# Row-register loads in the expert pair ring, and ordering of the slot-counter reset between routing waves

A Trainium2 kernel in raw Bass, reviewed for correctness before it was run.

## The reference

~~~python
import numpy as np
import jax
import jax.numpy as jnp
def _softmax(x, axis=-1):
    return jax.nn.softmax(x, axis=axis)
def _gelu(x):
    return jax.nn.gelu(x, approximate=True)
def _silu(x):
    return jax.nn.silu(x)
def _sigmoid(x):
    return jax.nn.sigmoid(x)
def _layernorm(x, axis=-1, eps=1e-05):
    m = jnp.mean(x, axis=axis, keepdims=True)
    v = jnp.var(x, axis=axis, keepdims=True)
    return (x - m) / jnp.sqrt(v + eps)
def _scatter_add(tgt, idx, src, axis=0):
    return tgt.at[idx].add(src)
def _segment_sum(src, seg, n):
    return jax.ops.segment_sum(src, seg, n)
kernel_name = 'mk_seq_postln_d1_jaxref_r4_4b3da6'
def setup_inputs(seed: int=0):
    np.random.seed(seed)
    _w = jnp.asarray
    def _L0_attn_setup():
        import jax, jax.numpy as jnp
        import numpy as np
        EMBED = 256
        HEADS = 16
        HDIM = EMBED // HEADS
        B, S = (4, 1024)
        key = jax.random.key(seed)
        ks = jax.random.split(key, 11)
        scale = 1.0 / np.sqrt(EMBED)
        def lin(k):
            return jax.random.uniform(k, (EMBED, EMBED), jnp.float32, -scale, scale)
        def bias(k):
            return jax.random.uniform(k, (EMBED,), jnp.float32, -scale, scale)
        return {'x': jax.random.normal(ks[0], (B, S, EMBED), jnp.float32), 'Wq': lin(ks[1]), 'bq': bias(ks[2]), 'Wk': lin(ks[3]), 'bk': bias(ks[4]), 'Wv': lin(ks[5]), 'bv': bias(ks[6]), 'Wg': lin(ks[7]), 'bg': bias(ks[8]), 'Wo': lin(ks[9]), 'bo': bias(ks[10])}
    _L0_attn_in = _L0_attn_setup()
    def _L0_ffn_setup():
        import jax, jax.numpy as jnp
        import numpy as np
        from jax import lax
        DIM = 256
        N_EXPERTS = 16
        TOPK = 4
        N_GROUPS = 4
        TOPK_GROUPS = 2
        ROUTE_SCALE = 1.0
        INTER = 128
        SHARED_INTER = 2 * INTER
        def _gate(x, gate_w):
            T = x.shape[0]
            logits = x @ gate_w.T
            scores = jax.nn.softmax(logits.astype(jnp.float32), axis=-1)
            original_scores = scores
            g = scores.reshape(T, N_GROUPS, N_EXPERTS // N_GROUPS)
            group_scores = g.max(axis=-1)
            _, gidx = lax.top_k(group_scores, TOPK_GROUPS)
            gmask = jnp.zeros_like(group_scores).at[jnp.arange(T)[:, None], gidx].set(1.0)
            masked = (g * gmask[..., None]).reshape(T, N_EXPERTS)
            _, indices = lax.top_k(masked, TOPK)
            weights = jnp.take_along_axis(original_scores, indices, axis=1)
            weights = weights * ROUTE_SCALE
            return (weights.astype(x.dtype), indices)
        key = jax.random.key(seed)
        ks = jax.random.split(key, 8)
        s = lambda fan_in: 1.0 / np.sqrt(fan_in)
        return {'x': jax.random.normal(ks[0], (2, 256, DIM), dtype=jnp.float32), 'gate_w': jax.random.normal(ks[1], (N_EXPERTS, DIM), dtype=jnp.float32) * s(DIM), 'w1': jax.random.normal(ks[2], (N_EXPERTS, DIM, INTER), dtype=jnp.float32) * s(DIM), 'w2': jax.random.normal(ks[3], (N_EXPERTS, INTER, DIM), dtype=jnp.float32) * s(INTER), 'w3': jax.random.normal(ks[4], (N_EXPERTS, DIM, INTER), dtype=jnp.float32) * s(DIM), 'ws1': jax.random.normal(ks[5], (DIM, SHARED_INTER), dtype=jnp.float32) * s(DIM), 'ws2': jax.random.normal(ks[6], (SHARED_INTER, DIM), dtype=jnp.float32) * s(SHARED_INTER), 'ws3': jax.random.normal(ks[7], (DIM, SHARED_INTER), dtype=jnp.float32) * s(DIM)}
    _L0_ffn_in = _L0_ffn_setup()
    _d = {'L0_attn_x': _L0_attn_in['x'], 'L0_attn_Wq': _L0_attn_in['Wq'], 'L0_attn_bq': _L0_attn_in['bq'], 'L0_attn_Wk': _L0_attn_in['Wk'], 'L0_attn_bk': _L0_attn_in['bk'], 'L0_attn_Wv': _L0_attn_in['Wv'], 'L0_attn_bv': _L0_attn_in['bv'], 'L0_attn_Wg': _L0_attn_in['Wg'], 'L0_attn_bg': _L0_attn_in['bg'], 'L0_attn_Wo': _L0_attn_in['Wo'], 'L0_attn_bo': _L0_attn_in['bo'], 'L0_ffn_gate_w': _L0_ffn_in['gate_w'], 'L0_ffn_w1': _L0_ffn_in['w1'], 'L0_ffn_w2': _L0_ffn_in['w2'], 'L0_ffn_w3': _L0_ffn_in['w3'], 'L0_ffn_ws1': _L0_ffn_in['ws1'], 'L0_ffn_ws2': _L0_ffn_in['ws2'], 'L0_ffn_ws3': _L0_ffn_in['ws3']}
    _x0 = _d['L0_attn_x']
    _d['L0_attn_x'] = jax.random.normal(jax.random.fold_in(jax.random.key(seed), 1), (8, 512, 256), dtype=_x0.dtype)
    del _x0
    return _d
def reference(L0_attn_x, L0_attn_Wq, L0_attn_bq, L0_attn_Wk, L0_attn_bk, L0_attn_Wv, L0_attn_bv, L0_attn_Wg, L0_attn_bg, L0_attn_Wo, L0_attn_bo, L0_ffn_gate_w, L0_ffn_w1, L0_ffn_w2, L0_ffn_w3, L0_ffn_ws1, L0_ffn_ws2, L0_ffn_ws3):
    def _L0_attn_ref(x, Wq, bq, Wk, bk, Wv, bv, Wg, bg, Wo, bo):
        import jax, jax.numpy as jnp
        import numpy as np
        EMBED = 256
        HEADS = 16
        HDIM = EMBED // HEADS
        B, S = (4, 1024)
        b, s, _ = x.shape
        def split_heads(t):
            return t.reshape(b, s, HEADS, HDIM).transpose(0, 2, 1, 3)
        q = split_heads(x @ Wq + bq)
        k = split_heads(x @ Wk + bk)
        v = split_heads(x @ Wv + bv)
        q = jax.nn.elu(q) + 1.0
        k = jax.nn.elu(k) + 1.0
        kv = jnp.einsum('bhsd,bhse->bhde', k, v)
        attn = jnp.einsum('bhsd,bhde->bhse', q, kv)
        attn = attn.transpose(0, 2, 1, 3).reshape(b, s, EMBED)
        gate = jax.nn.sigmoid(x @ Wg + bg)
        out = gate * attn @ Wo + bo
        return out
    def _L0_ffn_ref(x, gate_w, w1, w2, w3, ws1, ws2, ws3):
        import jax, jax.numpy as jnp
        import numpy as np
        from jax import lax
        DIM = 256
        N_EXPERTS = 16
        TOPK = 4
        N_GROUPS = 4
        TOPK_GROUPS = 2
        ROUTE_SCALE = 1.0
        INTER = 128
        SHARED_INTER = 2 * INTER
        def _gate(x, gate_w):
            T = x.shape[0]
            logits = x @ gate_w.T
            scores = jax.nn.softmax(logits.astype(jnp.float32), axis=-1)
            original_scores = scores
            g = scores.reshape(T, N_GROUPS, N_EXPERTS // N_GROUPS)
            group_scores = g.max(axis=-1)
            _, gidx = lax.top_k(group_scores, TOPK_GROUPS)
            gmask = jnp.zeros_like(group_scores).at[jnp.arange(T)[:, None], gidx].set(1.0)
            masked = (g * gmask[..., None]).reshape(T, N_EXPERTS)
            _, indices = lax.top_k(masked, TOPK)
            weights = jnp.take_along_axis(original_scores, indices, axis=1)
            weights = weights * ROUTE_SCALE
            return (weights.astype(x.dtype), indices)
        shape = x.shape
        xt = x.reshape(-1, DIM)
        T = xt.shape[0]
        weights, indices = _gate(xt, gate_w)
        c = jnp.zeros((T, N_EXPERTS), dtype=xt.dtype)
        c = c.at[jnp.arange(T)[:, None], indices].add(weights)
        h1 = jnp.einsum('td,edi->tei', xt, w1)
        h3 = jnp.einsum('td,edi->tei', xt, w3)
        a = jax.nn.silu(h1) * h3
        y = jnp.einsum('tei,eid,te->td', a, w2, c)
        z = jax.nn.silu(xt @ ws1) * (xt @ ws3) @ ws2
        return (y + z).reshape(shape)
    x = L0_attn_x
    x = _layernorm(x + _L0_attn_ref(x, L0_attn_Wq, L0_attn_bq, L0_attn_Wk, L0_attn_bk, L0_attn_Wv, L0_attn_bv, L0_attn_Wg, L0_attn_bg, L0_attn_Wo, L0_attn_bo), axis=-1)
    x = _layernorm(x + _L0_ffn_ref(x, L0_ffn_gate_w, L0_ffn_w1, L0_ffn_w2, L0_ffn_w3, L0_ffn_ws1, L0_ffn_ws2, L0_ffn_ws3), axis=-1)
    return x
_drawn_inputs = setup_inputs
def setup_inputs(seed=0):
    import zlib
    import numpy as np
    out = dict(_drawn_inputs(seed))
    spreads = {}
    factors = {'L0_attn_bq': 5.237, 'L0_attn_bk': 6.473, 'L0_attn_bo': 64.0}
    for name, (base, spread) in spreads.items():
        noise = np.random.default_rng([zlib.crc32(name.encode()), seed]).standard_normal(out[name].shape)
        drawn = base * np.exp(spread * noise) if base else spread * noise
        out[name] = jnp.asarray(drawn.astype(out[name].dtype))
    for name, factor in factors.items():
        out[name] = (out[name] * factor).astype(out[name].dtype)
    return out
~~~

## The kernel before

This version failed with a data race:

~~~text
RaceCondition: Single-core race (core 0)
WRITE(next_slot) without proper synchronization with prior op READ(next_slot) which is DVE instruction #314, but this WRITE is only synchronized with DVE instructions through #313.
Prior Instruction I-4380 : DVE TensorScalarPtr out=[dt.int32@fill_row_set:[[32, 1], [1, 16]]] in=[dt.float32@next_slot_set:[[16, 1], [1, 16]], 1] op0=AluOpType.subtract reverse0=False op1=AluOpType.bypass reverse1=False apply_transpose=False is_tensor_scalar_addr=False is_scalar_tensor_tensor=False is_tensor_tensor_scan=False negate_second_output=False  update:S[fill_rows_ready]++1
Current Instruction I-4382 : DVE TensorCopy wait:S[plan_step]>=1 out=[dt.float32@next_slot_set:[[16, 128], [1, 16]]] in=[dt.float32@plan_sb_set+440:[[456, 128], [1, 16]]] 
~~~

Parts that the change does not touch are left out, as marked.

~~~python
from contextlib import ExitStack
import concourse.bass as bass
from concourse import mybir
F32 = mybir.dt.float32
HI = mybir.dt.float16
LO = mybir.dt.bfloat16
U32 = mybir.dt.uint32
I32 = mybir.dt.int32
ALU = mybir.AluOpType
ACT = mybir.ActivationFunctionType
AX_X = mybir.AxisListType.X
P = 128
PLAN_STEPS = 8
LN_EPS = 1e-5
HDIM = 16
GROUPS = 4
TOP_GROUPS = 2
TOP_K = 4
TAKEN = -1.0
FILLER = -2.0
GATING_STEPS = 15
SLOT_STEPS = 3
def attention_and_experts(nc: bass.Bass, x, Wq, bq, Wk, bk, Wv, bv, Wg, bg, Wo, bo,
                          gate_w, w1, w2, w3, ws1, ws2, ws3, plan_consts, out):
    NB, S, D = x.shape
    KC = D // P
    TT = S // P
    E, _, INTER = w1.shape
    SHARED = ws1.shape[1] // INTER
    NCH = SHARED + E
    PAIRS = NCH // 2
    WAVES = 2
    WB = NB // WAVES
    WT = WB * TT
    NPAIR = WT * TOP_K // 2 + E
    PAIR = 2 * P
    MOST = WB * S // PAIR
    REGION = (MOST + 1) * PAIR
    SPARE = NPAIR - WT * TOP_K // 2
    SLOTS = E * REGION + SPARE * PAIR
    RING = 4
    GROUPS_OF_PAIRS = NPAIR // RING
    EARLY = WB - 1
    PLAN_GROUPS = 7
    FILL_ROWS = 512
    FILLS = SPARE * PAIR // FILL_ROWS
    FILLED = 16 * (FILLS + E)
    assert (P, KC, TT, E, INTER, SHARED) == (128, 2, 4, 16, 128, 2) and NPAIR == RING * GROUPS_OF_PAIRS
    assert NB == 8 and WAVES == 2 and PAIRS == 9 and S == 512 and GROUPS_OF_PAIRS == 2 * WB + 4
    assert SPARE * PAIR == FILLS * FILL_ROWS and FILLS == 8
    W13 = 2 * KC * INTER
    WCOLS = W13 + D
    EG = E // GROUPS
    xs_dram = [nc.dram_tensor(f"expert_in{w}", (SLOTS, D), F32, kind="Internal").ap() for w in range(WAVES)]
    ys_dram = [nc.dram_tensor(f"expert_out{w}", (SLOTS, D), F32, kind="Internal").ap() for w in range(WAVES)]
    with ExitStack() as ctx:
        def sb(name, shape, dt=F32):
            return ctx.enter_context(nc.sbuf_tensor(name, shape, dt))
        def bank(name):
            return ctx.enter_context(nc.psum_tensor(name, [P, 512], F32))
        def sem(name):
            return ctx.enter_context(nc.semaphore(name))
# ... lines 63 to 75 left out
        zeros = wa_flat[:, 0:FILL_ROWS * D // P]
        end_zeros = wa_flat[:, 0:PAIR * D // P].rearrange("p (t d) -> p t d", d=D)
        ident = sb("ident", [P, P])
        head_mask = sb("head_mask", [P, KC, P])
# ... lines 80 to 116 left out
        c_all = sb("c_all", [P, NB, TT, E])
        plan_sb = sb("plan_sb", [P, P + E * E + MOST + NPAIR + E])
        before_f = plan_sb[:, 0:P]
        up_to_e = plan_sb[:, P:P + E * E].rearrange("p (e f) -> p e f", e=E)
        starts = plan_sb[:, P + E * E:P + E * E + MOST]
        pair_no = plan_sb[:, P + E * E + MOST:P + E * E + MOST + NPAIR]
        region_start = plan_sb[:, P + E * E + MOST + NPAIR:]
        before = sb("before", [P, P], HI)
        ones = sb("ones", [P, P], HI)
# ... lines 126 to 135 left out
        c_of_slot = sb("c_of_slot", [P, NB * TT, TOP_K])
        pair_expert_f = sb("pair_expert_f", [1, NPAIR])
        pair_row_f = sb("pair_row_f", [1, NPAIR])
        pair_chunk = sb("pair_chunk", [1, WAVES * NPAIR, 1], I32)
        pair_row = sb("pair_row", [1, WAVES * NPAIR, 1], I32)
        fill_row = sb("fill_row", [1, WAVES * E, 1], I32)
        a_hi = [sb(f"a_hi{i}", [P, S], HI) for i in range(2)]
# ... lines 143 to 154 left out
        a_lo += [wa_lo[:, 0, i * S:(i + 1) * S] for i in range(2)]
        aT_hi = [wa_hi[:, 1, i * PAIR:(i + 1) * PAIR] for i in range(2)]
        aT_lo = [wa_lo[:, 1, i * PAIR:(i + 1) * PAIR] for i in range(2)]
        s_act = x_in[:, :, :].rearrange(flat)[:, 0:S]
        a_act = x_in[:, :, :].rearrange(flat)[:, S:2 * S]
# ... lines 160 to 167 left out
        stage_loaded, out_stored = sem("stage_loaded"), sem("out_stored")
        zeros_ready = sem("zeros_ready")
        zero_filled = [sem(f"zero_filled{w}") for w in range(WAVES)]
        fill_rows_ready, rows_ready = sem("fill_rows_ready"), sem("rows_ready")
        prefixed, slots_step = sem("prefixed"), sem("slots_step")
        dispatched = [sem(f"dispatched{b}") for b in range(NB)]
        xs_loaded = [sem(f"xs_loaded{r}") for r in range(RING)]
        ys_stored = [sem(f"ys_stored{r}") for r in range(RING)]
        y_gathered = [sem(f"y_gathered{i}") for i in range(RING)]
        const_step, const_ready = sem("const_step"), sem("const_ready")
        wa_hi_ready, wa_lo_ready = sem("wa_hi_ready"), sem("wa_lo_ready")
        gw_transposed, gw_hi_ready, gw_lo_ready = sem("gw_transposed"), sem("gw_hi_ready"), sem("gw_lo_ready")
        we_hi_ready, we_lo_ready = sem("we_hi_ready"), sem("we_lo_ready")
        x_transposed, xt_hi_ready, xt_lo_ready = sem("x_transposed"), sem("xt_hi_ready"), sem("xt_lo_ready")
        kv_projected, kv_biased = sem("kv_projected"), sem("kv_biased")
        k_min_ready, k_exp_ready, k_ready = sem("k_min_ready"), sem("k_exp_ready"), sem("k_ready")
        q_projected = sem("q_projected")
        q_exp_ready, q_ready = sem("q_exp_ready"), sem("q_ready")
        g_projected, gate_ready = sem("g_projected"), sem("gate_ready")
        kv_summed, kv_heads_ready = sem("kv_summed"), sem("kv_heads_ready")
        attended, gated_ready = sem("attended"), sem("gated_ready")
        wo_projected, x_biased, residual_ready = sem("wo_projected"), sem("x_biased"), sem("residual_ready")
        bn_ready, mv_ready, var_eps_ready, rstd_ready = sem("bn_ready"), sem("mv_ready"), sem("var_eps_ready"), sem("rstd_ready")
        x1_ready, x1_transposed, x1_kept = sem("x1_ready"), sem("x1_transposed"), sem("x1_kept")
        x1t_hi_ready, x1t_lo_ready = sem("x1t_hi_ready"), sem("x1t_lo_ready")
        logits_ready, gating_step, r_exp_ready = sem("logits_ready"), sem("gating_step"), sem("r_exp_ready")
        c_ready, counted, plan_step = sem("c_ready"), sem("counted"), sem("plan_step")
        count_consts_ready, slots_ready = sem("count_consts_ready"), sem("slots_ready")
        experts_ready, c_of_slot_ready, weight_step = sem("experts_ready"), sem("c_of_slot_ready"), sem("weight_step")
        xs_transposed, xst_hi_ready, xst_lo_ready = sem("xs_transposed"), sem("xst_hi_ready"), sem("xst_lo_ready")
        h_ready, pair_silu_ready, pair_a_ready = sem("h_ready"), sem("pair_silu_ready"), sem("pair_a_ready")
        at_hi_ready, at_lo_ready = sem("at_hi_ready"), sem("at_lo_ready")
        ys_ready, ys_copied, combined = sem("ys_ready"), sem("ys_copied"), sem("combined")
        h1_ready, h3_ready, silu_ready = sem("h1_ready"), sem("h3_ready"), sem("silu_ready")
        a_ready, a_hi_ready, a_lo_ready = sem("a_ready"), sem("a_hi_ready"), sem("a_lo_ready")
        down_done, shared_added = sem("down_done"), sem("shared_added")
        out_ready = sem("out_ready")
        def stage_sources(m):
            if isinstance(m, int) and m == 0:
                return [(ws1[:, s * INTER:(s + 1) * INTER], ws3[:, s * INTER:(s + 1) * INTER],
                         ws2[s * INTER:(s + 1) * INTER, :]) for s in range(SHARED)]
            return [(w1[2 * m - 2 + s], w3[2 * m - 2 + s], w2[2 * m - 2 + s]) for s in range(2)]
        def late(i, n):
            return not isinstance(i, int) or i >= n
        block = ctx.enter_context(nc.Block())
        @block.sync
        def _(sp):
            def load_x(b):
                sp.dma_start(x_in[:, :, :], x[b].rearrange("(t p) d -> p t d", p=P)).then_inc(x_loaded, 16)
            def load_stage(m):
                for s, (a1, a3, a2) in enumerate(stage_sources(m)):
                    for k, src in enumerate((a1, a3)):
                        dst = stage[:, s, 0:W13].rearrange("p (c k i) -> p c k i", c=KC, k=2)[:, :, k, :]
                        sp.dma_start(dst,
                                     src.rearrange("(c p) i -> p c i", p=P)).then_inc(stage_loaded, 16)
                    sp.dma_start(stage[:, s, W13:], a2).then_inc(stage_loaded, 16)
            load_x(0)
            for k, w in enumerate((Wk, Wv, Wq, Wg)):
                sp.dma_start(wa_stage[:, :, k * D:(k + 1) * D],
                             w.rearrange("(c p) n -> p c n", p=P)).then_inc(wa_loaded, 16)
            sp.dma_start(b_kv[:, 0:D], bk.partition_broadcast(P)).then_inc(small_loaded, 16)
            sp.dma_start(b_kv[:, D:], bv.partition_broadcast(P)).then_inc(small_loaded, 16)
            sp.dma_start(b_o[:, :], bo.partition_broadcast(P)).then_inc(small_loaded, 16)
            sp.dma_start(wo_sb[:, :, :], Wo.rearrange("(c p) n -> p c n", p=P)).then_inc(small_loaded, 16)
            sp.dma_start(gw_sb[:, :], gate_w).then_inc(small_loaded, 16)
            sp.dma_start(plan_sb[:, :], plan_consts).then_inc(small_loaded, 16)
            load_stage(0)
            spare = [x_[E * REGION:, :].rearrange("(n p r) d -> n p (r d)", p=P, r=FILL_ROWS // P) for x_ in xs_dram]
            def rows_of(dram, row):
                return dram[bass.ds(row, PAIR), :].rearrange("(t p) d -> p t d", p=P)
            def fill_spare(i):
                w = i // FILLS
                sp.dma_start(spare[w][i % FILLS], zeros).then_inc(zero_filled[w], 16)
            def fill_ends(w):
                sp.wait_ge(fill_rows_ready, w + 1)
                with sp.Fori(E * w, E * (w + 1)) as i:
                    row = sp.value_load(fill_row[0:1, i, :], min_val=0, max_val=SLOTS - PAIR)
                    sp.dma_start(rows_of(xs_dram[w], row), end_zeros).then_inc(zero_filled[w], 16)
            def next_x(b):
                sp.wait_ge(x_biased, b)
                load_x(b)
            def next_stage(m):
                sp.wait_ge(we_lo_ready, m)
                load_stage(m)
            next_x(1)
            next_stage(1)
            sp.wait_ge(zeros_ready, 1)
            next_x(2)
            next_x(3)
            next_stage(2)
            for b in range(2, 5):
                next_stage(2 * b - 1)
                for i in range(4 * (b - 2), 4 * (b - 1)):
                    fill_spare(i)
                next_x(b + 2)
                next_stage(2 * b)
            next_x(NB - 1)
            for i in range(12, WAVES * FILLS):
                fill_spare(i)
            def load_xs(w, p, r, first=False):
                if not first:
                    sp.wait_ge(xs_transposed, NPAIR * w + p - RING + 1)
                row = sp.value_load(pair_row[0:1, NPAIR * w + p, :], min_val=0, max_val=SLOTS - PAIR)
                sp.dma_start(xs[r][:, :, :], rows_of(xs_dram[w], row)).then_inc(xs_loaded[r], 16)
            def store_ys(w, p, r):
                sp.wait_ge(ys_copied, NPAIR * w + p + 1)
                row = sp.value_load(pair_row[0:1, NPAIR * w + p, :], min_val=0, max_val=SLOTS - PAIR)
                sp.dma_start(rows_of(ys_dram[w], row), ys[r][:, :, :]).then_inc(ys_stored[r], 16)
            def store_out(b):
                sp.wait_ge(out_ready, b + 1)
                sp.dma_start(out[b].rearrange("(t p) d -> p t d", p=P), o_sb[:, :, :]).then_inc(out_stored, 16)
            def group(w, q, first=False):
                for r in range(RING):
                    load_xs(w, RING * (q + 1) + r, r)
                    if r > 0:
                        store_ys(w, RING * q + r - 1, r - 1)
                    elif not first:
                        store_ys(w, RING * q - 1, RING - 1)
            last = GROUPS_OF_PAIRS - 1
            fill_ends(0)
            sp.wait_ge(rows_ready, 1)
            for b in range(WB):
                sp.wait_ge(dispatched[b], 16 * TT * TOP_K)
            sp.wait_ge(zero_filled[0], FILLED)
            sp.wait_ge(kv_summed, NB)
            for r in range(RING):
                load_xs(0, r, r, first=True)
            group(0, 0, first=True)
            with sp.Fori(0, 3) as q2:
                group(0, 2 * q2 + 1)
                group(0, 2 * q2 + 2)
            fill_ends(1)
            with sp.Fori(3, (last - 1) // 2) as q2:
                group(0, 2 * q2 + 1)
                group(0, 2 * q2 + 2)
            sp.wait_ge(rows_ready, 2)
            for b in range(WB, NB):
                sp.wait_ge(dispatched[b], 16 * TT * TOP_K)
            sp.wait_ge(zero_filled[1], FILLED)
            for r in range(RING):
                load_xs(1, r, r)
                store_ys(0, RING * last + r - 1, (r - 1) % RING)
            load_xs(1, RING, 0)
            store_ys(0, RING * last + RING - 1, RING - 1)
            for r in range(1, RING):
                load_xs(1, RING + r, r)
                store_ys(1, r - 1, r - 1)
            with sp.Fori(1, 3) as q2:
                group(1, 2 * q2 - 1)
                group(1, 2 * q2)
            with sp.Fori(1, WB) as b:
                store_out(b - 1)
                group(1, 2 * b + 3)
                group(1, 2 * b + 4)
            for r in range(-1, RING):
                store_ys(1, RING * last + r, r % RING)
            with sp.Fori(WB - 1, NB) as b:
                store_out(b)
            sp.wait_ge(out_stored, 16 * NB)
        @block.gpsimd
        def _(pool):
            pool.memset(ident[:, :], 0.0).then_inc(const_step, 1)
            pool.memset(head_mask[:, :, :], 1.0).then_inc(const_step, 1)
            pool.memset(earlier[:, :, :, :], 1.0).then_inc(const_step, 1)
            pool.memset(minus_half[:, :], -0.5).then_inc(const_ready, 1)
            pool.memset(eps[:, :], LN_EPS).then_inc(const_ready, 1)
            pool.memset(masked[:, :, E:], FILLER).then_inc(const_ready, 1)
            pool.wait_ge(const_step, 3)
            pool.affine_select(out=ident[:, :], in_=ident[:, :], compare_op=ALU.not_equal, fill=1.0,
                               base=0, pattern=[[-1, P]], channel_multiplier=1).then_inc(const_ready, 1)
            pool.affine_select(out=earlier[:, :, :, :], in_=earlier[:, :, :, :], compare_op=ALU.is_ge, fill=0.0,
                               base=-1, pattern=[[0, TT], [1, GROUPS], [-1, GROUPS]],
                               channel_multiplier=0).then_inc(const_ready, 1)
            heads = head_mask[:, :, :].rearrange("p c (h e) -> p c h e", e=HDIM)
            pool.affine_select(out=heads, in_=heads, compare_op=ALU.is_ge, fill=0.0, base=0,
                               pattern=[[0, KC], [-HDIM, P // HDIM], [0, HDIM]],
                               channel_multiplier=1).then_inc(const_step, 1)
            pool.wait_ge(const_step, 4)
            pool.affine_select(out=heads, in_=heads, compare_op=ALU.is_ge, fill=0.0, base=HDIM - 1,
                               pattern=[[0, KC], [HDIM, P // HDIM], [0, HDIM]],
                               channel_multiplier=-1).then_inc(const_ready, 1)
            pool.wait_ge(const_ready, 6)
            pool.wait_ge(small_loaded, 16 * 8)
            def rstd_of(ln):
                pool.wait_ge(mv_ready, ln + 1)
                pool.tensor_tensor(var_eps[:, :], mv[:, :, 1], eps[:, :], ALU.add).then_inc(var_eps_ready, 1)
                pool.wait_ge(var_eps_ready, ln + 1)
                pool.tensor_tensor(rstd[:, :], var_eps[:, :], minus_half[:, :], ALU.pow).then_inc(rstd_ready, 1)
            def split_lo(m):
                pool.wait_ge(we_hi_ready, m + 1)
                for s in range(2):
                    c = 2 * m + s
                    last = pool.tensor_tensor(we_lo[:, c, :], stage[:, s, :], we_hi[:, c, :], ALU.subtract)
                last.then_inc(we_lo_ready, 1)
            def x_plus_bias(b):
                pool.wait_ge(x_transposed, KC * (b + 1))
                for t in range(TT):
                    last = pool.tensor_tensor(x_all[:, b, t, :], x_in[:, t, :], b_o[:, :], ALU.add)
                last.then_inc(x_biased, 1)
            def dispatch(b, tiles):
                w = b // WB
                if tiles[0] == 0:
                    pool.wait_ge(slots_ready, b + 1)
                    pool.wait_ge(x1_kept, b + 1)
                for t in tiles:
                    for j in range(TOP_K):
                        pool.indirect_dma_start(xs_dram[w], bass.IndirectOffsetOnAxis(ap=slots[:, b, t, j:j + 1], axis=0),
# ... lines 375 to 550 left out
        def _(dve):
# ... lines 552 to 586 left out
            def x_plus_bias(b):
                dve.wait_ge(x_transposed, KC * (b + 1))
                dve.tensor_tensor(x_all[:, b, :, :], x_in[:, :, :],
                                  b_o[:, :].unsqueeze(1).to_broadcast([P, TT, D]), ALU.add).then_inc(x_biased, 1)
            def normalize(rows, outs, ln, done):
                dve.wait_ge(rstd_ready, ln + 1)
                for t in range(TT):
                    last = dve.tensor_scalar(outs(t), rows(t), mv[:, t, 0:1], rstd[:, t:t + 1],
                                             ALU.subtract, ALU.mult)
                last.then_inc(done, 1)
            def residual(b, has_prev):
                dve.wait_ge(x_biased, b + 1)
                if has_prev:
                    dve.wait_ge(x1_transposed, KC * b)
                    dve.wait_ge(x1_kept, b)
                for h in range(2):
                    dve.wait_ge(wo_projected, 2 * b + h + 1)
                    dve.tensor_tensor(x1_sb[:, 2 * h:2 * h + 2, :],
                                      y_bank[h][:, :].rearrange("p (t d) -> p t d", t=2),
                                      x_all[:, b, 2 * h:2 * h + 2, :], ALU.add).then_inc(residual_ready, 1)
                dve.wait_ge(residual_ready, 2 * b + 2)
                norm_stats(x1_rows, b)
            def routing_head(b):
                at = GATING_STEPS * b
                logits = t_bank[1][:, 0:TT * E].rearrange("p (t e) -> p t e", t=TT)
                per_tile = [P, TT, E]
                dve.wait_ge(logits_ready, b + 1)
                dve.tensor_reduce(r_max[:, :], logits, AX_X, ALU.max).then_inc(gating_step, 1)
                dve.wait_ge(gating_step, at + 1)
                dve.tensor_tensor(r_sub[:, :, :], logits, r_max[:, :].unsqueeze(2).to_broadcast(per_tile),
                                  ALU.subtract).then_inc(gating_step, 1)
            def routing_tail(b):
                at = GATING_STEPS * b
                per_tile = [P, TT, E]
                dve.wait_ge(r_exp_ready, b + 1)
                dve.tensor_reduce(r_sum[:, :], r_exp[:, :, :], AX_X, ALU.add).then_inc(gating_step, 1)
                dve.wait_ge(gating_step, at + 3)
                dve.reciprocal(r_inv[:, :], r_sum[:, :]).then_inc(gating_step, 1)
                dve.wait_ge(gating_step, at + 4)
                dve.tensor_tensor(score[:, :, :], r_exp[:, :, :], r_inv[:, :].unsqueeze(2).to_broadcast(per_tile),
                                  ALU.mult).then_inc(gating_step, 1)
                dve.wait_ge(gating_step, at + 5)
                grouped = score[:, :, :].rearrange("p t (g e) -> p t g e", g=GROUPS)
                dve.tensor_reduce(g_max[:, :, :], grouped, AX_X, ALU.max).then_inc(gating_step, 1)
                dve.wait_ge(gating_step, at + 6)
                pairs = [P, TT, GROUPS, GROUPS]
                other = g_max[:, :, :].unsqueeze(2).to_broadcast(pairs)
                own = g_max[:, :, :].unsqueeze(3).to_broadcast(pairs)
                dve.tensor_tensor(g_gt[:, :, :, :], other, own, ALU.is_gt)
                dve.tensor_tensor(g_eq[:, :, :, :], other, own, ALU.is_equal).then_inc(gating_step, 1)
                dve.wait_ge(gating_step, at + 7)
                dve.tensor_tensor(g_eq[:, :, :, :], g_eq[:, :, :, :], earlier[:, :, :, :], ALU.mult).then_inc(gating_step, 1)
                dve.wait_ge(gating_step, at + 8)
                dve.tensor_tensor(g_gt[:, :, :, :], g_gt[:, :, :, :], g_eq[:, :, :, :], ALU.add).then_inc(gating_step, 1)
                dve.wait_ge(gating_step, at + 9)
                dve.tensor_reduce(g_rank[:, :, :], g_gt[:, :, :, :], AX_X, ALU.add).then_inc(gating_step, 1)
                dve.wait_ge(gating_step, at + 10)
                dve.tensor_scalar(g_sel[:, :, :], g_rank[:, :, :], float(TOP_GROUPS), None, ALU.is_lt).then_inc(gating_step, 1)
                dve.wait_ge(gating_step, at + 11)
                dve.tensor_tensor(masked[:, :, 0:E].rearrange("p t (g e) -> p t g e", g=GROUPS), grouped,
                                  g_sel[:, :, :].unsqueeze(3).to_broadcast([P, TT, GROUPS, EG]),
                                  ALU.mult).then_inc(gating_step, 1)
                dve.wait_ge(gating_step, at + 12)
                dve.memset(wait_pad[:, :], 0.0)
                for t in range(TT):
                    last = dve.max(top8[:, t, :], masked[:, t, 0:E])
                last.then_inc(gating_step, 1)
                dve.wait_ge(gating_step, at + 13)
                dve.memset(top8[:, :, TOP_K:], FILLER).then_inc(gating_step, 1)
                dve.wait_ge(gating_step, at + 14)
                dve.memset(wait_pad[:, :], 0.0)
                for t in range(TT):
                    last = dve.match_replace(marked[:, t, :], top8[:, t, :], masked[:, t, :], TAKEN)
                last.then_inc(gating_step, 1)
                dve.wait_ge(gating_step, at + 15)
                dve.tensor_scalar(sel_all[:, b, :, :], marked[:, :, 0:E], TAKEN, None, ALU.is_equal)
                dve.scalar_tensor_tensor(c_all[:, b, :, :], marked[:, :, 0:E], TAKEN, score[:, :, :],
                                         ALU.is_equal, ALU.mult).then_inc(c_ready, 1)
            def assign_slots(b, bank):
                at = SLOT_STEPS * b
                counts = bank[:, TT * E:(2 * TT + 1) * E].rearrange("p (t e) -> p t e", e=E)
                dve.wait_ge(counted, b + 1)
                dve.tensor_tensor(prefix[:, :, :], counts[:, 0:TT, :],
                                  next_slot[:, :].unsqueeze(1).to_broadcast([P, TT, E]), ALU.add).then_inc(slots_step, 1)
                dve.wait_ge(slots_step, at + 1)
                dve.tensor_tensor(next_slot[:, :], next_slot[:, :], counts[:, TT, :], ALU.add).then_inc(prefixed, 1)
                dve.tensor_tensor(slot_of[:, b, :, :], prefix[:, :, :], sel_all[:, b, :, :], ALU.mult).then_inc(slots_step, 1)
                dve.wait_ge(slots_step, at + 2)
                dve.memset(wait_pad[:, :], 0.0)
                for t in range(TT):
                    last = dve.max(slot8[:, b, t, :], slot_of[:, b, t, :])
                last.then_inc(slots_step, 1)
                dve.wait_ge(slots_step, at + 3)
                dve.tensor_scalar(slots[:, b, :, :], slot8[:, b, :, 0:TOP_K], 1.0, None, ALU.subtract).then_inc(slots_ready, 1)
            def count_region(w, last_batch):
                dve.wait_ge(prefixed, last_batch + 2)
                dve.tensor_tensor(total[:, :], next_slot[:, :], region_start, ALU.subtract).then_inc(plan_step, 1)
                dve.tensor_scalar(fill_row[:, E * w:E * (w + 1), 0], next_slot[0:1, :], 1.0, None,
                                  ALU.subtract).then_inc(fill_rows_ready, 1)
                dve.wait_ge(plan_step, PLAN_STEPS * w + 1)
                dve.tensor_copy(next_slot[:, :], region_start)
            def plan_pairs(w, part):
                at = PLAN_STEPS * w
                over = work[:, 0:E * MOST].rearrange("p (e j) -> p e j", e=E)
                ahead = work[:, E * MOST:E * MOST + E * E].rearrange("p (e f) -> p e f", e=E)
                ended = work[0:1, 0:NPAIR * E].rearrange("p (g e) -> p g e", g=NPAIR)
                skipped = work[0:1, NPAIR * E:2 * NPAIR * E].rearrange("p (g e) -> p g e", g=NPAIR)
                if part == 0:
                    dve.wait_ge(we_lo_ready, PAIRS)
                    dve.wait_ge(plan_step, at + 1)
                    dve.tensor_tensor(over, total[:, :].unsqueeze(2).to_broadcast([P, E, MOST]),
                                      starts.unsqueeze(1).to_broadcast([P, E, MOST]), ALU.is_gt).then_inc(plan_step, 1)
                if part == 1:
                    dve.wait_ge(plan_step, at + 2)
                    dve.tensor_reduce(n_pairs[:, :], over, AX_X, ALU.add).then_inc(plan_step, 1)
                if part == 2:
                    dve.wait_ge(plan_step, at + 3)
                    dve.tensor_tensor(ahead, n_pairs[:, :].unsqueeze(1).to_broadcast([P, E, E]), up_to_e,
                                      ALU.mult).then_inc(plan_step, 1)
                    dve.tensor_scalar(region_left[:, :], n_pairs[:, :], -float(PAIR), float(REGION), ALU.mult, ALU.add)
                if part == 3:
                    dve.wait_ge(plan_step, at + 4)
                    dve.tensor_reduce(pairs_end[:, :], ahead, AX_X, ALU.add).then_inc(plan_step, 1)
                if part == 4:
                    dve.wait_ge(plan_step, at + 5)
                    dve.tensor_tensor(ended, pair_no[0:1, :].unsqueeze(2).to_broadcast([1, NPAIR, E]),
                                      pairs_end[0:1, :].unsqueeze(1).to_broadcast([1, NPAIR, E]), ALU.is_ge).then_inc(plan_step, 1)
                if part == 5:
                    dve.wait_ge(plan_step, at + 6)
                    dve.tensor_reduce(pair_expert_f[:, :], ended, AX_X, ALU.add)
                    dve.tensor_tensor(skipped, ended, region_left[0:1, :].unsqueeze(1).to_broadcast([1, NPAIR, E]),
                                      ALU.mult).then_inc(plan_step, 1)
                if part == 6:
                    dve.wait_ge(plan_step, at + 7)
                    dve.tensor_reduce(pair_row_f[:, :], skipped, AX_X, ALU.add).then_inc(plan_step, 1)
                    dve.tensor_scalar(pair_chunk[:, NPAIR * w:NPAIR * (w + 1), 0], pair_expert_f[:, :], float(E - 1), float(SHARED),
                                      ALU.min, ALU.add).then_inc(experts_ready, 1)
                if part == 7:
                    dve.wait_ge(plan_step, at + 8)
                    dve.scalar_tensor_tensor(pair_row[:, NPAIR * w:NPAIR * (w + 1), 0], pair_no[0:1, :], float(PAIR),
                                             pair_row_f[:, :], ALU.mult, ALU.add).then_inc(rows_ready, 1)
            def weigh_slots(i, part):
                rows = slice(8 * i, 8 * (i + 1))
                by_slot = [P, 8, TOP_K, E]
                match = work[:, 0:8 * TOP_K * E].rearrange("p (t k e) -> p t k e", t=8, k=TOP_K)
                at = 2 * i
                if part == 0:
                    if i > 0:
                        dve.wait_ge(c_of_slot_ready, i)
                    dve.wait_ge(rows_ready, WAVES)
                    dve.tensor_tensor(match, slot_of[:, :, :, :].rearrange("p b t e -> p (b t) e")[:, rows, :].unsqueeze(2).to_broadcast(by_slot),
                                      slot8[:, :, :, 0:TOP_K].rearrange("p b t k -> p (b t) k")[:, rows, :].unsqueeze(3).to_broadcast(by_slot),
                                      ALU.is_equal).then_inc(weight_step, 1)
                if part == 1:
                    dve.wait_ge(weight_step, at + 1)
                    tiles = c_all[:, 2 * i:2 * i + 2, :, :].rearrange("p b t e -> p (b t) e")
                    dve.tensor_tensor(match, match, tiles.unsqueeze(2).to_broadcast(by_slot), ALU.mult).then_inc(weight_step, 1)
                if part == 2:
                    dve.wait_ge(weight_step, at + 2)
                    dve.tensor_reduce(c_of_slot[:, rows, :], match, AX_X, ALU.add).then_inc(c_of_slot_ready, 1)
            def batch(b, prev, prev2, nxt, plan=None):
                if prev:
                    apply_gate(b - 1, prev2)
                kv_bias(b, 0, prev)
                kv_bias(b, 1, prev)
                if prev2:
                    routing_tail(b - 2)
                if prev:
                    residual(b - 1, prev2)
                kv_bias(b, 2, prev)
                kv_bias(b, 3, prev)
                dve.wait_ge(kv_biased, TT * (b + 1))
                dve.tensor_scalar(k_min[:, :, :], kv[:, :, 0:D], 0.0, None, ALU.min).then_inc(k_min_ready, 1)
                if prev:
                    normalize(x1_rows, x1_rows, b - 1, x1_ready)
                if nxt:
                    xt_lo(b + 1)
                if isinstance(b, int) and b == NB - 1:
                    x_plus_bias(b)
                def q_elu(c):
                    dve.wait_ge(q_exp_ready, KC * b + c + 1)
                    dve.scalar_tensor_tensor(q_fm[:, c, :], q_exp[:, c, :], 1.0, q_fm[:, c, :],
                                             ALU.min, ALU.add).then_inc(q_ready, 1)
                q_elu(0)
                dve.wait_ge(k_exp_ready, b + 1)
                dve.scalar_tensor_tensor(kv[:, :, 0:D], kv[:, :, 0:D], 0.0, k_min[:, :, :],
                                         ALU.max, ALU.add).then_inc(k_ready, 1)
                q_elu(1)
                if prev:
                    x1t_lo(b - 1)
                dve.wait_ge(kv_summed, b + 1)
                if prev:
                    dve.wait_ge(attended, KC * b)
                dve.tensor_tensor(kv_heads[:, :, :], kv_bank[0][:, 0:KC * P].rearrange("p (c n) -> p c n", c=KC),
                                  head_mask[:, :, :], ALU.mult).then_inc(kv_heads_ready, 1)
                if prev:
                    routing_head(b - 1)
                if prev2:
                    assign_slots(b - 2, t_bank[1])
                if plan:
                    count_region(0, WB - 1)
# ... lines 788 to 954 left out
        def _(pe):
# ... lines 956 to 1127 left out
            def chunk_of(g):
                return pe.value_load(pair_chunk[0:1, g, :], min_val=SHARED, max_val=NCH - 1)
            def up_pair(g, r, chunk):
                pe.wait_ge(xst_lo_ready, g + 1)
                for k in range(2):
                    for c in range(KC):
                        cols = slice((c * 2 + k) * INTER, (c * 2 + k + 1) * INTER)
                        last = product(h_banks[r % 2][0][:, k * PAIR:(k + 1) * PAIR],
                                       we_hi[:, chunk, cols], we_lo[:, chunk, cols],
                                       xsT_hi[r % 2][:, c, :], xsT_lo[r % 2][:, c, :], c == 0, c == KC - 1)
                last.then_inc(h_ready, 1)
            def down_pair(g, r, chunk):
# ... lines 1140 to 1146 left out
                pe.matmul(dst, aT_hi[r % 2][:, tok], w2_lo, start=False, stop=True)
                dst, tok = y_bank[r % 2][:, D:], slice(P, PAIR)
                pe.matmul(dst, aT_hi[r % 2][:, tok], w2_lo, start=True, stop=False)
                pe.matmul(dst, aT_hi[r % 2][:, tok], w2_hi, start=False, stop=False)
# ... lines 1151 to 1193 left out
_INS = ["L0_attn_x", "L0_attn_Wq", "L0_attn_bq", "L0_attn_Wk", "L0_attn_bk", "L0_attn_Wv", "L0_attn_bv",
# ... lines 1195 to 1205 left out
def kernel(**inputs):
# ... lines 1207 to 1214 left out
    for name in _INS + ["plan_consts"]:
        a = _np.ascontiguousarray(sources[name])
        arrays[f"in_{name}"] = a
        args.append(nc.dram_tensor(f"in_{name}", a.shape, mybir.dt.from_np(a.dtype), kind="ExternalInput").ap())
    shape = arrays["in_L0_attn_x"].shape
    args.append(nc.dram_tensor("out_0", shape, F32, kind="ExternalOutput").ap())
# ... lines 1221 to 1224 left out
~~~

## The change

The kernel routes tokens to experts in two waves. After each wave it turns the per-expert slot counters into region totals and rows to zero-fill, then resets the counters for the next wave. This revision makes the Vector engine wait until the fill rows have been derived from `next_slot` before overwriting it with `region_start`. It also reads each pair's DRAM row into a Sync-engine register before waiting for a ring buffer, so the register load overlaps the wait.

~~~diff
--- before.py
+++ after.py
@@ -264,15 +264,15 @@
             next_x(NB - 1)
             for i in range(12, WAVES * FILLS):
                 fill_spare(i)
             def load_xs(w, p, r, first=False):
+                row = sp.value_load(pair_row[0:1, NPAIR * w + p, :], min_val=0, max_val=SLOTS - PAIR)
                 if not first:
                     sp.wait_ge(xs_transposed, NPAIR * w + p - RING + 1)
-                row = sp.value_load(pair_row[0:1, NPAIR * w + p, :], min_val=0, max_val=SLOTS - PAIR)
                 sp.dma_start(xs[r][:, :, :], rows_of(xs_dram[w], row)).then_inc(xs_loaded[r], 16)
             def store_ys(w, p, r):
+                row = sp.value_load(pair_row[0:1, NPAIR * w + p, :], min_val=0, max_val=SLOTS - PAIR)
                 sp.wait_ge(ys_copied, NPAIR * w + p + 1)
-                row = sp.value_load(pair_row[0:1, NPAIR * w + p, :], min_val=0, max_val=SLOTS - PAIR)
                 sp.dma_start(rows_of(ys_dram[w], row), ys[r][:, :, :]).then_inc(ys_stored[r], 16)
             def store_out(b):
                 sp.wait_ge(out_ready, b + 1)
                 sp.dma_start(out[b].rearrange("(t p) d -> p t d", p=P), o_sb[:, :, :]).then_inc(out_stored, 16)
@@ -683,8 +683,9 @@
                 dve.tensor_tensor(total[:, :], next_slot[:, :], region_start, ALU.subtract).then_inc(plan_step, 1)
                 dve.tensor_scalar(fill_row[:, E * w:E * (w + 1), 0], next_slot[0:1, :], 1.0, None,
                                   ALU.subtract).then_inc(fill_rows_ready, 1)
                 dve.wait_ge(plan_step, PLAN_STEPS * w + 1)
+                dve.wait_ge(fill_rows_ready, w + 1)
                 dve.tensor_copy(next_slot[:, :], region_start)
             def plan_pairs(w, part):
                 at = PLAN_STEPS * w
                 over = work[:, 0:E * MOST].rearrange("p (e j) -> p e j", e=E)
~~~

## The check

The check is the build for the chip, then a run in the instruction-level simulator with its race detector on. The run must end, and the outputs must be finite and agree with the reference within bounds. The ways it can end:

A. it passes
B. a data race: two accesses to the same memory (SBUF, PSUM or DRAM) that nothing orders, a PSUM bank conflict among them
C. a semaphore race: a wait that different increments can meet, or an increment or clear that is not ordered with a wait and can change what the wait sees
D. deadlock or hang: instructions wait on each other for ever, whether the build finds the cycle, the simulator stops, or the run times out
E. NaN or inf turns up in an output or on the way
F. wrong values: finite, but they differ from the reference by more than the check allows
G. a read of memory that was never written or still holds another tile's data, or an access out of bounds
H. the build refuses the kernel: no space, an operand or instruction that the hardware rules do not allow, or a check of the builder such as low-precision accumulation
I. the chip stops the program with an error

## The review, before the run

**The reported race.** `count_region` reads `next_slot` twice, for `total` (which increments `plan_step`) and for `fill_row` (which increments `fill_rows_ready`), then overwrites it. The old wait, `PLAN_STEPS * w + 1`, covered only the first read.
- The new `dve.wait_ge(fill_rows_ready, w + 1)` covers the second read. The only visible increment is one per wave, issued by the same queue just before the wait, so the value reaches 1 and then 2. The wait cannot hang and no other increment can meet it.

**The reset value and its next reader.** `tensor_copy(next_slot, region_start)` has no increment. The Trainium skill's VectorE page says program order does not protect a same-engine read after write, so this needs closing.
- For wave 0 the next reader is `assign_slots(4)`, one batch later. Before it, batch 6 waits on `kv_biased`, which Vector instructions issued after the copy increment. `plan_pairs` part 1 waits on `plan_step` 2 in the same way.
- For wave 1 no visible code reads `next_slot` after the copy.

**Plan steps.** `count_region` gives 1 and parts 0 to 6 give 7, which makes 8 = `PLAN_STEPS`.
- - `region_left` and `pair_expert_f` are each read after a wait on a later Vector increment, and `pair_row_f` after a wait on its own.
- Their wave-1 rewrites wait on `plan_step` 9 or more, which covers the wave-0 readers. The pattern that failed does not recur here.

**Moved `value_load`.** `pair_row` is written only in part 7, which increments `rows_ready`.
- Every wave-0 `load_xs` and `store_ys` follows `sp.wait_ge(rows_ready, 1)`. Every wave-1 call follows `rows_ready, 2`. The ring waits were never what protected this read.
- The wave-1 write covers entries 48 to 95, while wave-0 loads read 0 to 47.
- The waits on `xs_transposed` and `ys_copied` still precede `dma_start`, so the buffers stay protected.
- The row register now lives across one wait whose count is computed. The number of loads is unchanged, so register pressure is a small risk.

**Ring indices.** `NPAIR` = 48 and `last` = 11.
- Wave 0 loads 0–3, then 4–47. Its stores run from 0 to 47, the last five interleaved with wave 1's first loads.
- Wave 1 loads 0–7, then groups 1 to 10 load 8–47. The final five stores are 43–47.

**Zero fills.** `FILLED` = 16·(8+16) = 384, matching 8 spare fills and 16 end fills per wave.
- `fill_row` is `next_slot - 1`, the first free row. With at most 2048 tokens per expert and `REGION` = 2304, its 256 rows stay inside the region and cover the last pair's padding.
- Dispatch writes rows below `fill_row`, so the two are disjoint. The loads wait for both `dispatched` and `zero_filled`.
- The largest spare row is 36864 + 15·256 = 40704 = `SLOTS - PAIR`, so the load's bound holds.

**Least trusted: `fill_ends(1)`.** It sends `end_zeros` from `wa_flat` in the middle of wave 0's expert work.
- - If an elided buffer, such as the `ys` ring, reuses those columns and nothing orders the two, the DMA would race. The visible aliases are on `wa_hi`, `wa_lo` and `x_in`, not on `wa_flat`.
- It also blocks Sync after the loads of group 7, so `count_region(1)` must run before the Vector engine needs more. `PLAN_GROUPS = 7` agrees with that placement, but the call is elided.
- The old run stopped when the first `fill_row` was made, so neither end fill has been exercised.

**Numerics.** Slot numbers stay near 40960, exact in fp32. The change leaves the arithmetic alone, and no uninitialised pad row is left in the pairs that are loaded.

Chances: A 69%, B 14%, C 2%, D 5%, E 1%, F 5%, G 2%, H 2%, I 0%.
Forecast: A.

## The result

The version passed the check.

## Why

**The reset of `next_slot`.** The earlier run decides this place. Its report names the read that makes `fill_row` as instruction #314 and says the reset was "only synchronized with DVE instructions through #313".
- The old wait, `dve.wait_ge(plan_step, PLAN_STEPS * w + 1)`, is met by the instruction that makes `total`, which comes before the `fill_row` read in code order.
- The report shows `plan_step` >= 1 on the writing instruction, so it is the wave-0 reset.
- The new `dve.wait_ge(fill_rows_ready, w + 1)` is met by the `fill_row` instruction itself. The printed code increments that semaphore once per wave, so the values are 1 and 2.
- A fixed count of 1 would already be met in wave 1 and would leave the same gap there. The same line placed after the copy would also leave the gap. Neither was run.

**The next reader of the reset value.** The copy has no increment, so a wait on a later Vector instruction must cover it.
- `assign_slots(b - 2)` serves batch 3 in trip 5 and batch 4 in trip 6. The wave-0 reset must therefore fall in trip 5.
- In trip 6, `routing_tail(4)` comes before `assign_slots(4)`. There `at` is 60. Four finished batches give 60 `gating_step` increments, and `routing_head(4)` in trip 5 gives 2 more.
- The 63rd comes from the `r_sum` reduction, issued after the copy. So `dve.wait_ge(gating_step, at + 3)` cannot pass before an instruction younger than the copy has finished.

**The moved `value_load`.** In the printed code `pair_row` is written only in part 7 of `plan_pairs`, which increments `rows_ready`.
- Sync passes `sp.wait_ge(rows_ready, 1)` before any wave-0 load from `pair_row` and `sp.wait_ge(rows_ready, 2)` before any wave-1 load from it.
- The wave-1 write covers entries 48 to 95, while wave-0 loads read entries 0 to 47. The hoist moves each read ahead of a ring wait only, never ahead of a `rows_ready` wait.
- The ring waits on `xs_transposed` and `ys_copied` still stand before the same `dma_start` calls as in the old code; the first four loads (`first=True`) had no ring wait before either. Had the `dma_start` moved up with the load, it could overwrite `xs[r]` before its transpose, or store `ys[r]` before its copy (not run).
- No wait was reordered against another wait on Sync, so the move adds no cycle.

**Fill rows and counts.** `fill_ends(w)` waits for `fill_rows_ready` at `w + 1` and reads only that wave's 16 entries. `FILLED` is 16 · (8 + 16) = 384, the full count of that wave's fills, so the loads do not start on a partial count.

**What is not settled.**
- The two edits were run together. The report concerns only `next_slot`, which the hoist does not touch, but neither edit was run alone.
- The initial setting of `next_slot`, the later users of `wa_flat` and the calls of `plan_pairs` are in lines left out. For them the pass is the evidence, not a printed line.
- Pair rows depend on the routing, and the pass covers only the inputs of its run. No timing is shown, so any gain from the hoist is unknown.

## On a chip

The Trainium skill's VectorE page reports stale same-engine reads on trn2 when no semaphore or intervening instruction separates two Vector instructions; here the reset and its next reader are separated by waits in the code, but no chip run is shown. Whether the earlier row load saves time on a chip rests on nothing shown.

## The review in hindsight

The review was right. The deciding step was to pair each of the two reads of `next_slot` with the semaphore its own instruction increments, and to see that the old wait covered "only the first read". It then asked separately what covers the reset's next reader, and what had protected `pair_row` before the hoist.

Two points were looser than they read. For the next reader it relied on `kv_biased`, whose increments are in lines left out. The printed `dve.wait_ge(gating_step, at + 3)` in `routing_tail` proves the same thing by count.

It also said the old run stopped "when the first `fill_row` was made". The report's current instruction is the `TensorCopy` that follows, and how far Sync had got by then is not printed. Its least trusted place, `fill_ends(1)`, held in the run.

## What to carry to other kernels

When a buffer is overwritten after several reads on the same engine, find the last read in code order and check that a wait ahead of the overwrite reaches that instruction's increment or that of a younger compute instruction of the engine (an explicit drain serves too); a wait that reaches only an earlier read leaves the later one open, as the failed run showed. Then find the overwrite's next reader and count out a wait ahead of it, on the overwrite itself or, on a strict-FIFO engine such as VectorE (not for DMAs), on a compute instruction younger than the overwrite, or find an explicit drain between the two. When a register load is moved ahead of a wait, ask which wait really orders the loaded bytes, and check that the load still follows that one and the DMA still follows the other.
